# A change to a kernel

A Trainium2 kernel in raw Bass. Each change is traced through the code before it is run; then its result is given, and at the end why.

## The inputs

From the reference program:

~~~python
kernel_name = 'mk_perceiver_d1_seqx_r4_6f04aa'
~~~

The reference program's inputs, by name, type and shape:

~~~text
x: float32 [1, 128, 1024]
ctx_4096: float32 [1, 12544, 1024]
L0_xattn_Wq: float32 [1024, 1024]
L0_xattn_Wk: float32 [1024, 256]
L0_xattn_Wv: float32 [1024, 256]
L0_xattn_Wo: float32 [1024, 1024]
L0_attn_Lambda_ri: float32 [64, 2]
L0_attn_p_ri: float32 [64, 2]
L0_attn_q_ri: float32 [64, 2]
L0_attn_Vc_ri: float32 [64, 64, 2]
L0_attn_Ct_ri: float32 [1, 64, 2]
L0_attn_Bp: float32 [64, 1]
L0_attn_D: float32 [1]
L0_attn_log_step: float32 [1]
L0_ffn_weight_quantized: float32 [1024, 1024]
L0_ffn_x_scale: float32 []
L0_ffn_bias: float32 [1024]
~~~

## The kernel

This version passes the check below. Parts that the changes do not touch are left out, as marked.

~~~python
from contextlib import ExitStack
import numpy as np
import concourse.bass as bass
from concourse import mybir
F32 = mybir.dt.float32
F32R = mybir.dt.float32r
ALU = mybir.AluOpType
ACT = mybir.ActivationFunctionType
AX = mybir.AxisListType
P = 128
DIM = 1024
CH = DIM // P
HEADS, KV_HEADS, HD = 32, 8, 32
REP = HEADS // KV_HEADS
KV = KV_HEADS * HD
SK = 12544
BLK = 256
TPB = BLK // P
NB = SK // BLK
UA = 2
UB = 2
PEELED = 6
STATES = 64
QMAX = 127.0
ROUND = 1.5 * 2.0 ** 23
SCALE = HD ** -0.5
FILLS = CH // 2
ROWS_B = 3 * HD + 2
assert NB * BLK == SK and (NB - PEELED - 1) % UA == 0 and (NB - 1) % UB == 0 and PEELED % UA == 0
PIECES = [[(0, 2, 0), (2, 2, 1), (4, 1, 2), (5, 2, 0), (7, 2, 1), (9, 1, 2), (10, 2, 0), (12, 2, 1), (14, 1, 2),
# ... lines 31 to 33 left out
NP = len(PIECES[0])
AHEAD = 3
SLOTS = TPB * KV_HEADS
DVE_RUNS = [[(0, 2), (2, 2), (4, 2), (8, 2), (10, 2), (12, 2)],
            [(0, 2), (2, 3), (5, 3), (8, 2), (10, 3), (13, 3)]]
NR = len(DVE_RUNS[0])
PE_SLOTS = [6, 7, 14, 15]
def piece_of(slot, odd):
    return next(k for k, (first, n, _) in enumerate(PIECES[odd]) if first <= slot < first + n)
def run_of(slot, odd):
    return max(k for k, (first, _) in enumerate(DVE_RUNS[odd]) if first <= slot)
def since_last_use(k, odd):
    both = [p[2] for p in PIECES[1 - odd]] + [p[2] for p in PIECES[odd]]
    at = NP + k
    return next(d for d in range(1, at + 1) if both[at - d] == both[at])
def build(nc, x, ctxt, wq, wk, wv, wo, lam, p_ri, q_ri, vc, ct, bp, dskip, log_step, wf, x_scale, bias,
          trig_lines, trig_parts, out):
    kt_dram = nc.dram_tensor("kt_dram", (NB, 2, 2, P, BLK), F32, kind="Internal").ap()
    v_dram = nc.dram_tensor("v_dram", (NB, P, TPB * KV), F32, kind="Internal").ap()
    kpad = nc.dram_tensor("kpad", (P + DIM,), F32, kind="Internal")
    with ExitStack() as top:
        def on(stack, name, shape, dt=F32):
            return stack.enter_context(nc.sbuf_tensor(name, shape, dt))
        def bank(stack, name, cols):
            return stack.enter_context(nc.psum_tensor(name, [P, cols], F32))
        def sem(name):
            return top.enter_context(nc.semaphore(name))
        xs = on(top, "xs", [P, DIM])
        hn = on(top, "hn", [P, DIM])
        qstack = on(top, "qstack", [P, HEADS * P], F32R)
# ... lines 64 to 107 left out
        with ExitStack() as sa:
            wkv_hi = on(sa, "wkv_hi", [P, CH, 2 * KV], F32R)
            wkv_lo = on(sa, "wkv_lo", [P, CH, 2 * KV], F32R)
            wkv = on(sa, "wkv", [P, CH, 2 * KV])
            cin = [on(sa, f"cin{i}", [P, TPB, DIM]) for i in range(2)]
            k_hi = [on(sa, f"k_hi{i}", [P, 2, BLK], F32R) for i in range(2)]
            k_lo = [on(sa, f"k_lo{i}", [P, 2, BLK], F32R) for i in range(2)]
            v_out = [on(sa, f"v_out{i}", [P, TPB * KV]) for i in range(2)]
            qbd = on(sa, "qbd", [P, 2, 4, REP * P], F32R)
            mxb = [on(sa, f"mxb{i}", [P, HEADS]) for i in range(2)]
            c_hi = [on(sa, f"c_hi{i}", [P, CH, BLK], F32R) for i in range(2)]
            c_lo = [on(sa, f"c_lo{i}", [P, CH, BLK], F32R) for i in range(2)]
            tps = [bank(sa, f"tps{i}", 512) for i in range(2)]
            kps = bank(sa, "kps", 512)
            vps = bank(sa, "vps", 512)
            sps = [bank(sa, f"sps{i}", 1024) for i in range(2)]
        with ExitStack() as sb:
            prob = on(sb, "prob", [P, SLOTS * 512])
            lacc = on(sb, "lacc", [P, KV_HEADS * 512])
            wos = on(sb, "wos", [P, 2, REP, DIM])
            wfs = on(sb, "wfs", [P, CH, DIM])
            lpart = on(sb, "lpart", [P, 512])
            po = bank(sb, "po", 1024)
            sc = [bank(sb, "sc0", 1024), bank(sb, "sc1", 1024), bank(sb, "sc2", 512)]
            lps = bank(sb, "lps", 512)
        d_x, d_wq, d_small, d_lines = sem("d_x"), sem("d_wq"), sem("d_small"), sem("d_lines")
        d_wkv = [sem(f"d_wkv{i}") for i in range(4)]
        d_ctx = [sem(f"d_ctx{i}") for i in range(2)]
        d_ko = [sem(f"d_ko{i}") for i in range(2)]
        d_vo = [sem(f"d_vo{i}") for i in range(2)]
        d_kv = [sem(f"d_kv{i}") for i in range(UB)]
        d_m, d_z, d_kp, d_g, d_out = sem("d_m"), sem("d_z"), sem("d_kp"), sem("d_g"), sem("d_out")
        d_wo, d_wf, d_fin = sem("d_wo"), sem("d_wf"), sem("d_fin")
        identity, consts = sem("identity"), sem("consts")
        norm_chain = sem("norm_chain")
        var_ready, std_ready = sem("var_ready"), sem("std_ready")
        pool_chain = sem("pool_chain")
        w_hi_done, w_lo_done = sem("w_hi_done"), sem("w_lo_done")
        h_ready, hT_filled, hT_ready = sem("h_ready"), sem("hT_filled"), sem("hT_ready")
        q_filled, q_hi_done, qbd_zero, qbd_done, q_done = (sem("q_filled"), sem("q_hi_done"), sem("qbd_zero"),
                                                          sem("qbd_done"), sem("q_done"))
        t_filled, c_hi_done, c_lo_done = sem("t_filled"), sem("c_hi_done"), sem("c_lo_done")
        k_filled, k_hi_done, k_lo_done = sem("k_filled"), sem("k_hi_done"), sem("k_lo_done")
# ... lines 151 to 161 left out
        l_filled, attn_done, tail_mm, tail_v, tail_a = (sem("l_filled"), sem("attn_done"), sem("tail_mm"),
                                                        sem("tail_v"), sem("tail_a"))
        def block_ctx(b):
            return ctxt[0].rearrange("(b p t) d -> b p t d", p=P, t=TPB)[b]
        def weight_part(t, s):
            return t[:, 4 * (s % 2):4 * (s % 2) + 4, KV * (s // 2):KV * (s // 2) + KV]
        def sweep_a_loop(eng, step):
            with eng.Fori(0, (NB - PEELED - 1) // UA) as i:
                for j in range(UA):
                    step(i * UA + (PEELED + j), i + PEELED // UA, j)
        ONE_BEHIND = [[(-1, g)] for g in range(8)]
        NONE = [[] for _ in range(8)]
        TWO_BLOCKS = [[(-2, 2 * g), (-2, 2 * g + 1)] for g in range(4)] + [[(-1, 2 * g), (-1, 2 * g + 1)] for g in range(4)]
        CATCH_UP = [[(-1, 2 * g), (-1, 2 * g + 1)] for g in range(4)] + [[(0, 2 * g), (0, 2 * g + 1)] for g in range(4)]
        FILL_AFTER = {1: 0, 3: 1, 4: 2, 6: 3}
        block = top.enter_context(nc.Block())
        @block.sync
        def _(sp):
            sp.dma_start(xs[:, :], x[0]).then_inc(d_x, 16)
            for b in range(2):
                sp.dma_start(cin[b][:, :, :], block_ctx(b)).then_inc(d_ctx[b], 16)
            sp.wait_ge(w_lo_done, 4)
            sp.dma_start(wkv[:, :, :], wq.rearrange("(c p) n -> p c n", p=P)[:, :, DIM // 2:]).then_inc(d_wq, 16)
            sp.wait_ge(consts, 1)
            sp.dma_start(kpad.ap()[0:P].rearrange("(a n) -> a n", a=1), zrow[:, :]).then_inc(d_z, 16)
            def store(b, par):
                sp.wait_ge(k_lo_done, b + 1)
                sp.dma_start(kt_dram[b, 0].rearrange("h p t -> p h t"), k_hi[par][:, :, :].bitcast(F32))\
                  .then_inc(d_ko[par], 16)
                sp.dma_start(kt_dram[b, 1].rearrange("h p t -> p h t"), k_lo[par][:, :, :].bitcast(F32))\
                  .then_inc(d_ko[par], 16)
                sp.wait_ge(v_done, b + 1)
                sp.dma_start(v_dram[b], v_out[par][:, :]).then_inc(d_vo[par], 16)
            def step(b, turn, par):
                sp.wait_ge(t_filled, FILLS * (b + 1))
                sp.dma_start(cin[par][:, :, :], block_ctx(b + 2)).then_inc(d_ctx[par], 16)
                store(b, par)
            def load_kv(b, par):
                for r, part in enumerate((0, 1, 0)):
                    sp.dma_start(kst[par][HD * r:HD * r + HD, :, :].bitcast(F32),
                                 kt_dram[b, part].rearrange("h (g d) t -> d (h g) t", d=HD)).then_inc(d_kv[par], 16)
                sp.dma_start(vst[par][:, :, :], v_dram[b].rearrange("p (t n) -> p t n", t=TPB)).then_inc(d_kv[par], 16)
            for b in range(PEELED):
                step(b, b // UA, b % UA)
            with sp.Fori(0, (NB - PEELED - 3) // UA) as i:
                for j in range(UA):
                    step(i * UA + (PEELED + j), None, j)
            step(NB - 3, None, 0)
            store(NB - 2, 1)
            sp.wait_ge(kst_ones, UB)
            for par in range(2):
# ... lines 213 to 218 left out
            for part in range(2):
                r = 3 * HD + part
                sp.dma_start(qstack[r:r + 1, :].bitcast(F32), mneg[:, part, :].bitcast(F32)).then_inc(d_m, 16)
            sp.wait_ge(d_ko[0], 32 * ((NB + 1) // 2))
            sp.wait_ge(d_vo[0], 16 * ((NB + 1) // 2))
            for r in range(4):
                for a in range(2):
                    sp.dma_start(wos[HD * r:HD * r + HD, a, :, :],
                                 wo.rearrange("(a r h d) n -> a r d h n", a=2, r=4, h=REP)[a, r]).then_inc(d_wo, 16)
            sp.dma_start(wfs[:, :, :], wf.rearrange("(c p) n -> p c n", p=P)).then_inc(d_wf, 16)
            sp.dma_start(biasb[:, :], bias.partition_broadcast(P)).then_inc(d_fin, 16)
# ... lines 230 to 232 left out
            sp.wait_ge(d_kp, 16)
            sp.dma_start(gt[:, :], bass.AP(tensor=kpad, offset=1, ap=[[1, P], [1, DIM]])).then_inc(d_g, 16)
            with sp.Fori(0, (NB - 1) // UB - 1) as i:
                for j in range(UB):
# ... lines 237 to 241 left out
            sp.wait_ge(tail_v, TV_OUT)
            sp.dma_start(out[0], hn[:, :]).then_inc(d_out, 16)
            sp.wait_ge(d_out, 16)
        @block.gpsimd
        def _(pool):
            links = [0]
            def link(ins):
                links[0] += 1
                ins.then_inc(pool_chain, 1)
                pool.wait_ge(pool_chain, links[0])
# ... lines 252 to 266 left out
            pool.dma_start(parts[:, :], trig_parts).then_inc(d_lines, 16)
            pool.memset(qbd[:, :, :, :].bitcast(F32), 0.0).then_inc(qbd_zero, 1)
            pool.memset(ones[:, :], 1.0).then_inc(consts, 1)
            pool.memset(warm[:, :], 1.0).then_inc(consts, 1)
            TT, TS, STT = pool.tensor_tensor, pool.tensor_scalar, pool.scalar_tensor_tensor
# ... lines 272 to 295 left out
            def xs_(t, ri):
                return bass.AP(tensor=t, offset=ri, ap=[[4, STATES], [2, 2], [0, 2]])
            def ys_(t, ri):
                return bass.AP(tensor=t, offset=ri, ap=[[4, STATES], [0, 2], [2, 2]])
            def k22(ap):
                return ap.rearrange("p (a b) -> p a b", a=2)
# ... lines 302 to 309 left out
            link(pool.tensor_copy(v2a, v1i))
            TS(v2b, v1r, -1.0, None, ALU.mult).then_inc(s4_w, 1)
            pool.wait_ge(cau_copied, 1)
            br, bn = parts[:, 0:8], parts[:, 8:16]
            def g(n, w=8):
                return g1[:, n, 0:w]
            def k_of(k, ri):
                return cau[:, :, 4 * ri + k]
            def cmul(xr, xi, yr, yi, outr, outi, conj_y=False):
                link(TT(g(10), xr, yr, ALU.mult))
                link(TT(g(11), xi, yi, ALU.mult))
                link(TT(outr, g(10), g(11), ALU.add if conj_y else ALU.subtract))
                link(TT(g(10), xi, yr, ALU.mult))
                link(TT(g(11), xr, yi, ALU.mult))
                link(TT(outi, g(10), g(11), ALU.subtract if conj_y else ALU.add))
# ... lines 325 to 337 left out
            def at_(n):
                return bass.AP(tensor=g1, offset=16 * n, ap=[[192, P], [0, 8], [1, 8]])
# ... lines 340 to 349 left out
            TT(be2[:, :, :, 0:1], be[:, :, :, 0:1], be[:, :, :, 1:2], ALU.add).then_inc(s4_b, 1)
            pool.wait_ge(q_filled, 1)
            pool.wait_ge(s4_b, 1)
            for n, t in enumerate(kst):
                pool.memset(t[3 * HD:, :, :].bitcast(F32), 1.0).then_inc(kst_ones, 1)
                pool.wait_ge(kst_ones, n + 1)
        @block.scalar
        def _(act):
            for n, w in enumerate((wk, wv)):
                for half in range(2):
                    cs = slice(half * CH // 2, (half + 1) * CH // 2)
                    act.dma_start(wkv[:, cs, KV * n:KV * n + KV], w.rearrange("(c p) n -> p c n", p=P)[:, cs, :])\
                       .then_inc(d_wkv[2 * n + half], 16)
            act.dma_start(wqs[:, :, :], wq.rearrange("(c p) n -> p c n", p=P)[:, :, 0:DIM // 2]).then_inc(d_wq, 16)
            def square_root(n):
                act.wait_ge(var_ready, n)
                act.activation(rstd[:, :], rstd[:, :], ACT.Sqrt).then_inc(std_ready, 1)
            def fill_hi(b, f, par):
                act.wait_ge(t_filled, FILLS * b + f + 1)
                act.activation(c_hi[par][:, 2 * f:2 * f + 2, :].rearrange("p c t -> p (c t)"), tps[f % 2][:, :],
                               ACT.Copy).then_inc(c_hi_done, 1)
            square_root(1)
            fill_hi(0, 0, 0)
            fill_hi(0, 1, 0)
            act.wait_ge(hT_filled, 1)
            act.activation(hT[:, :, :].rearrange("p c t -> p (c t)"), sps[1][:, :], ACT.Copy).then_inc(hT_ready, 1)
            for s in range(4):
                act.wait_ge(d_wkv[s], 16)
                act.activation(weight_part(wkv_hi, s), weight_part(wkv, s), ACT.Copy).then_inc(w_hi_done, 1)
                if s < 2:
                    fill_hi(0, 2 + s, 0)
            act.wait_ge(d_small, 16 * 9)
            act.activation(s4e[:, 0:1], s4n[:, 3:4], ACT.Exp, scale=-1.0).then_inc(step_exp, 1)
            def step(b, turn, par, last=False):
                nxt = 1 - par
                if not last:
                    fill_hi(b + 1, 0, nxt)
                    fill_hi(b + 1, 1, nxt)
                act.wait_ge(k_filled, b + 1)
                if not (isinstance(b, int) and b < 2):
                    act.wait_ge(s_filled, (b - 1) * KV_HEADS)
                    act.wait_ge(d_ko[par], 32 * turn)
                act.activation(k_hi[par][:, :, :].rearrange("p h t -> p (h t)"), kps[:, :], ACT.Copy)\
                   .then_inc(k_hi_done, 1)
                if not last:
                    fill_hi(b + 1, 2, nxt)
                    fill_hi(b + 1, 3, nxt)
                act.wait_ge(v_filled, b + 1)
                if not (isinstance(b, int) and b < 2):
                    act.wait_ge(d_vo[par], 16 * turn)
                act.activation(v_out[par][:, :], vps[:, :], ACT.Copy).then_inc(v_done, 1)
            step(0, 0, 0)
            act.wait_ge(q_filled, 1)
            for rows in range(2):
                for r in range(REP):
                    act.activation(
                        qstack[HD * rows:HD * rows + HD, :].rearrange("d (g r q) -> d g r q", g=KV_HEADS, r=REP)[:, :, r, :],
                        sps[0][HD * r:HD * r + HD, :].rearrange("d (g q) -> d g q", g=KV_HEADS),
                        ACT.Copy).then_inc(q_hi_done, 1)
            for b in range(1, PEELED):
                step(b, b // UA, b % UA)
            sweep_a_loop(act, step)
            step(NB - 1, (NB - 1) // UA, 0, last=True)
            act.wait_ge(ker_filled, 1)
            act.activation(ksb[:, :], kps[:, 0:8], ACT.Copy).then_inc(ker_done, 1)
            def exps(b, odd, first=False):
                for k, (slot, n, buf) in enumerate(PIECES[odd]):
                    act.wait_ge(sc_filled, b * NP + (k + 1))
                    if not first:
                        last = slot + n - 1
                        on_pe = odd and any(slot <= s <= last for s in PE_SLOTS)
                        act.wait_ge(pv_done, b * 4 + (0 if on_pe else last // 4 + 1 - 4))
                        act.wait_ge(sum_done, b * NR + (run_of(last, 1 - odd) + 1 - NR))
                    act.activation(prob[:, 512 * slot:512 * (slot + n)], sc[buf][:, 0:512 * n], ACT.Exp, scale=SCALE)\
                       .then_inc(exp_done, 1)
            exps(0, 0, first=True)
            with act.Fori(0, (NB - 1) // UB) as i:
                for j in range(UB):
                    exps(i * UB + (1 + j), (1 + j) % 2)
            act.wait_ge(pv_done, 4 * NB)
            act.activation(lpart[2 * HD:, :], lps[0:2 * HD, :], ACT.Copy).then_inc(lps_moved, 1)
            act.wait_ge(consts, 3)
            act.activation(warm[:, :], warm[:, :], ACT.Sqrt)
            for n, need in ((1, 2), (2, 4)):
                square_root(n + 1)
                act.wait_ge(tail_mm, need)
                act.activation(aT[:, :, :].rearrange("p c t -> p (c t)"), sc[1][:, :], ACT.Copy).then_inc(tail_a, 1)
        @block.tensor
        def _(pe):
            def fill(b, f, turn, par):
                if f == 0:
                    pe.wait_ge(d_ctx[par], 16 * (turn + 1))
                if not (isinstance(b, int) and b == 0 and f < 2):
                    pe.wait_ge(c_lo_done, b * FILLS + (f - 1))
                for c in range(2):
                    for t in range(TPB):
                        last = pe.transpose(tps[f % 2][:, BLK * c + P * t:BLK * c + P * t + P],
                                            cin[par][:, t, P * (2 * f + c):P * (2 * f + c + 1)], ident[:, :])
                last.then_inc(t_filled, 1)
            def proj(b, seg, par):
                if seg == 0 and not (isinstance(b, int) and b == 0):
                    pe.wait_ge(k_lo_done, b)
                if seg == 4 and not (isinstance(b, int) and b == 0):
                    pe.wait_ge(v_done, b)
                if seg < 2:
                    pe.wait_ge(c_lo_done, b * FILLS + 2 * (seg + 1))
                if isinstance(b, int) and b == 0 and seg in (0, 1, 4, 5):
                    pe.wait_ge(w_lo_done, 2 * (seg // 4) + seg % 2 + 1)
                half = (seg // 2) % 2
                for c in range(4 * (seg % 2), 4 * (seg % 2) + 4):
                    if seg < 4:
                        cols = slice(P * half, P * half + P)
                        dst = kps[:, BLK * half:BLK * half + BLK]
                        ops = [(wkv_hi[:, c, cols], c_hi[par][:, c, :]), (wkv_hi[:, c, cols], c_lo[par][:, c, :]),
                               (wkv_lo[:, c, cols], c_hi[par][:, c, :])]
                    else:
                        rows = slice(P * half, P * half + P)
                        dst = vps[:, KV * half:KV * half + KV]
                        ops = [(c_hi[par][:, c, rows], wkv_hi[:, c, KV:]), (c_hi[par][:, c, rows], wkv_lo[:, c, KV:]),
                               (c_lo[par][:, c, rows], wkv_hi[:, c, KV:])]
                    for n, (stationary, moving) in enumerate(ops):
                        last = pe.matmul(dst, stationary, moving, start=(c == 0 and n == 0), stop=(c == CH - 1 and n == 2))
                if seg == 3:
                    last.then_inc(k_filled, 1)
                if seg == 7:
                    last.then_inc(v_filled, 1)
            def score(b, g, par, early=False):
                if g == 0:
                    pe.wait_ge(k_hi_done, b + 1)
                if not (early and g < 2):
                    pe.wait_ge(s_maxed, b * KV_HEADS + (g - 1))
                for r in range(REP):
                    last = pe.matmul(sps[g % 2][:, BLK * r:BLK * r + BLK], qbd[:, g // 4, g % 4, P * r:P * r + P],
                                     k_hi[par][:, g // 4, :], start=True, stop=True)
                last.then_inc(s_filled, 1)
            def step(b, turn, par, scores=ONE_BEHIND, last=False, after_cau=False):
                nxt = 1 - par
                for seg in range(8):
                    proj(b, seg, par)
                    if after_cau and seg == 1:
                        pe.wait_ge(cau_copied, 1)
                    for back, g in scores[seg]:
                        score(b + back, g, (par + back) % 2, early=isinstance(b, int) and b + back == 0)
                    if not last and seg in FILL_AFTER:
                        fill(b + 1, FILL_AFTER[seg], turn + par, nxt)
            pe.wait_ge(identity, 1)
            fill(0, 0, 0, 0)
            fill(0, 1, 0, 0)
            pe.wait_ge(h_ready, 1)
            for c in range(CH):
                last = pe.transpose(sps[1][:, P * c:P * c + P], hn[:, P * c:P * c + P], ident[:, :])
            last.then_inc(hT_filled, 1)
            fill(0, 2, 0, 0)
            fill(0, 3, 0, 0)
            step(0, 0, 0, scores=NONE)
            pe.wait_ge(hT_ready, 1)
            pe.wait_ge(d_wq, 32)
            for j in range(CH):
                w = (wqs, wkv)[j // 4]
                for c in range(CH):
                    last = pe.matmul(sps[0][:, P * j:P * j + P], w[:, c, P * (j % 4):P * (j % 4) + P], hT[:, c, :],
                                     start=(c == 0), stop=(c == CH - 1))
            last.then_inc(q_filled, 1)
            step(1, 0, 1, scores=NONE)
            pe.wait_ge(qbd_done, 4)
            pe.wait_ge(q_done, 4)
            pe.wait_ge(q_hi_done, 2 * REP)
            step(2, 1, 0, scores=TWO_BLOCKS)
            step(3, 1, 1)
            step(4, 2, 0)
            pe.wait_ge(s4_w, 1)
            pe.wait_ge(s_maxed, 4 * KV_HEADS)
            for a in range(CH):
                for ri in range(2):
                    last = pe.matmul(sps[1][:, 8 * a:8 * a + 8], s4w[:, ri, P * a:P * a + P], s4v[:, ri, :],
                                     start=(ri == 0), stop=(ri == 1))
            last.then_inc(cau_filled, 1)
            step(5, 2, 1, after_cau=True)
            sweep_a_loop(pe, step)
            step(NB - 1, (NB - 1) // UA, 0, scores=CATCH_UP, last=True)
            pe.wait_ge(s4_b, 1)
            pe.wait_ge(k_lo_done, NB)
# ... lines 532 to 537 left out
            pe.transpose(tps[0][0:HEADS, 0:P], mrun[:, :], ident[:, :]).then_inc(mT_filled, 1)
            pe.wait_ge(m_done, 1)
            pe.wait_ge(ker_done, 1)
            pe.wait_ge(v_done, NB)
            pe.wait_ge(consts, 3)
            pe.wait_ge(d_m, 32)
            def piece_scores(b, k, odd, turn, first=False):
                slot, n, buf = PIECES[odd][k]
                if k == 0:
                    pe.wait_ge(d_kv[odd], 64 * (turn + 1))
                if not (first and k < 3):
                    pe.wait_ge(exp_done, b * NP + (k + 1 - since_last_use(k, odd)))
                for m in range(n):
                    t, g = (slot + m) // KV_HEADS, (slot + m) % KV_HEADS
                    last = pe.matmul(sc[buf][:, 512 * m:512 * m + 512], kst[odd][0:ROWS_B, g, P * t:P * t + P],
                                     qstack[0:ROWS_B, 512 * g:512 * g + 512], start=True, stop=True)
                last.then_inc(sc_filled, 1)
            def probs_values(b, quad, odd, first=False, last_block=False):
                pe.wait_ge(exp_done, b * NP + (piece_of(4 * quad + 3, odd) + 1))
                t, half = quad // 2, quad % 2
                flags = {"start": first and t == 0, "stop": last_block and t == TPB - 1, "skip_group_check": True}
                for g4 in range(4):
                    g, at = 4 * half + g4, 512 * (4 * quad + g4)
                    last = pe.matmul(po[HD * g4:HD * g4 + HD, 512 * half:512 * half + 512],
                                     vst[odd][:, t, HD * g:HD * g + HD], prob[:, at:at + 512], **flags)
                if quad == 3 and not odd:
                    for n, slot in enumerate(PE_SLOTS):
                        last = pe.matmul(lps[HD * n:HD * n + HD, :], ones[:, :], prob[:, 512 * slot:512 * slot + 512],
                                         start=first, stop=False, skip_group_check=True)
                last.then_inc(pv_done, 1)
            def step_b(b, odd, turn_next, first=False, last=False):
                for k in range(NP):
                    if k + AHEAD < NP:
                        piece_scores(b, k + AHEAD, odd, None, first=first)
                    elif not last:
                        piece_scores(b + 1, k + AHEAD - NP, 1 - odd, turn_next)
                    for quad in range(4):
                        if piece_of(4 * quad + 3, odd) == k:
                            probs_values(b, quad, odd, first=first, last_block=last)
# ... lines 577 to 625 left out
        def _(dve):
            links, norms = [0], [0]
            def link(ins):
                links[0] += 1
                ins.then_inc(norm_chain, 1)
                dve.wait_ge(norm_chain, links[0])
            def chunks(t, reverse=False):
                v = t[:, :].rearrange("p (c i) -> p c i", c=CH)
                return v[:, :, ::-1] if reverse else v
            def layer_norm(dst, src, reverse=False):
                for k in range(2):
                    last = dve.bn_stats(stats[:, k, :], src[:, 512 * k:512 * k + 512])
                link(last)
                link(dve.bn_aggr(mv[:, :], stats[:, :, :].rearrange("p a b -> p (a b)")))
                norms[0] += 1
                dve.tensor_scalar(rstd[:, :], mv[:, 1:2], 1e-5, None, ALU.add).then_inc(var_ready, 1)
                dve.wait_ge(std_ready, norms[0])
                link(dve.reciprocal(rstd[:, :], rstd[:, :]))
                return dve.tensor_scalar(chunks(dst, reverse), chunks(src), mv[:, 0:1], rstd[:, 0:1], ALU.subtract, ALU.mult)
            dve.memset(mrun[:, :], -3.0e38)
            dve.wait_ge(d_x, 16)
            layer_norm(hn, xs).then_inc(h_ready, 1)
            def fill_lo(b, f, par):
                dve.wait_ge(c_hi_done, b * FILLS + (f + 1))
                dve.tensor_tensor(c_lo[par][:, 2 * f:2 * f + 2, :].rearrange("p c t -> p (c t)"), tps[f % 2][:, :],
                                  c_hi[par][:, 2 * f:2 * f + 2, :].rearrange("p c t -> p (c t)").bitcast(F32),
                                  ALU.subtract).then_inc(c_lo_done, 1)
            fill_lo(0, 0, 0)
            fill_lo(0, 1, 0)
            for s in range(4):
                dve.wait_ge(w_hi_done, s + 1)
                dve.tensor_tensor(weight_part(wkv_lo, s), weight_part(wkv, s), weight_part(wkv_hi, s).bitcast(F32),
                                  ALU.subtract).then_inc(w_lo_done, 1)
                if s < 2:
                    fill_lo(0, 2 + s, 0)
            def quad_max(b, g, par):
                dve.wait_ge(s_filled, b * KV_HEADS + (g + 1))
                dve.tensor_reduce(mxb[par][:, REP * g:REP * g + REP],
                                  sps[g % 2][:, :].rearrange("p (r t) -> p r t", r=REP), AX.X, ALU.max)\
                   .then_inc(s_maxed, 1)
            def running(b, par):
                dve.wait_ge(s_maxed, (b + 1) * KV_HEADS)
                if not (isinstance(b, int) and b == 0):
                    dve.wait_ge(run_maxed, b)
                dve.tensor_tensor(mrun[:, :], mrun[:, :], mxb[par][:, :], ALU.max).then_inc(run_maxed, 1)
            def step(b, turn, par, scores=ONE_BEHIND, last=False, invert=False):
                nxt = 1 - par
                for seg in range(8):
                    if invert and seg % 2:
                        dve.wait_ge(s4_sq, 1)
                        cols = slice(DIM // 8 * (seg - 1), DIM // 8 * (seg + 1))
                        dve.reciprocal(s4m[:, 0, cols], s4m[:, 0, cols]).then_inc(s4_inv, 1)
                    if seg == 4:
                        dve.wait_ge(k_hi_done, b + 1)
                        if not (isinstance(b, int) and b < 2):
                            dve.wait_ge(d_ko[par], 32 * turn)
                        dve.tensor_tensor(k_lo[par][:, :, :].rearrange("p h t -> p (h t)"), kps[:, :],
                                          k_hi[par][:, :, :].rearrange("p h t -> p (h t)").bitcast(F32),
                                          ALU.subtract).then_inc(k_lo_done, 1)
                    for back, g in scores[seg]:
                        quad_max(b + back, g, (par + back) % 2)
                        if g == KV_HEADS - 1:
                            running(b + back, (par + back) % 2)
                    if not last and seg in FILL_AFTER:
                        fill_lo(b + 1, FILL_AFTER[seg], nxt)
            step(0, 0, 0, scores=NONE)
            dve.wait_ge(d_small, 16 * 9)
            link(dve.tensor_tensor(vcb[:, :, :], vcs[:, :, :],
                                   bass.AP(tensor=bps, offset=0, ap=[[STATES, STATES], [1, STATES], [0, 2]]), ALU.mult))
            dve.tensor_reduce(s4y[:, 0:2], vcb[:, :, :].rearrange("p m r -> p r m"), AX.X, ALU.add).then_inc(b_ready, 1)
            link(dve.tensor_scalar(stp[:, :], xsc[:, :], 1e-8, 1.0 / QMAX, ALU.max, ALU.mult))
            link(dve.reciprocal(stp_inv[:, :], stp[:, :]))
            dve.wait_ge(q_hi_done, REP)
            dve.wait_ge(qbd_zero, 1)
            for g4 in range(4):
                dve.tensor_copy(qbd[HD * g4:HD * g4 + HD, :, g4, :],
                                qstack[0:HD, :].rearrange("d (a g n) -> d a g n", a=2, g=4)[:, :, g4, :])\
                   .then_inc(qbd_done, 1)
            def query_lo(r):
                dve.tensor_tensor(
                    qstack[2 * HD:3 * HD, :].rearrange("d (g r q) -> d g r q", g=KV_HEADS, r=REP)[:, :, r, :],
                    sps[0][HD * r:HD * r + HD, :].rearrange("d (g q) -> d g q", g=KV_HEADS),
                    qstack[0:HD, :].bitcast(F32).rearrange("d (g r q) -> d g r q", g=KV_HEADS, r=REP)[:, :, r, :],
                    ALU.subtract).then_inc(q_done, 1)
            step(1, 0, 1, scores=NONE)
            dve.wait_ge(q_hi_done, 2 * REP)
            for r in range(REP):
                query_lo(r)
            step(2, 1, 0, scores=TWO_BLOCKS)
            step(3, 1, 1, invert=True)
            step(4, 2, 0)
            dve.wait_ge(cau_filled, 1)
            dve.tensor_copy(cau[:, :, :].rearrange("p a k -> p (a k)"), sps[1][:, 0:64]).then_inc(cau_copied, 1)
            step(5, 2, 1)
            dve.wait_ge(s4_sq, 2)
            dve.reciprocal(g1[:, 8, 0:8], g1[:, 8, 0:8]).then_inc(s4_inv, 1)
            sweep_a_loop(dve, step)
            step(NB - 1, (NB - 1) // UA, 0, scores=CATCH_UP, last=True)
            dve.wait_ge(mT_filled, 1)
            dve.tensor_scalar(mneg[:, 0, :], tps[0][0:HEADS, 0:P], -1.0, None, ALU.mult).then_inc(m_hi_done, 1)
            dve.wait_ge(m_hi_done, 1)
            dve.scalar_tensor_tensor(out=mneg[:, 1, :], in0=tps[0][0:HEADS, 0:P], scalar=-1.0,
                                     in1=mneg[:, 0, :].bitcast(F32), op0=ALU.mult, op1=ALU.subtract).then_inc(m_done, 1)
            def sums(b, odd, first=False):
                for k, (slot, n) in enumerate(DVE_RUNS[odd]):
                    at = 512 * (slot % KV_HEADS)
                    acc = lacc[:, at:at + 512 * n]
                    new = prob[:, 512 * slot:512 * (slot + n)]
                    dve.wait_ge(exp_done, b * NP + (piece_of(slot + n - 1, odd) + 1))
                    if first and k == 0:
                        dve.memset(lacc[:, 512 * 6:], 0.0).then_inc(lacc_zero, 1)
                    if first and slot < KV_HEADS:
# ... lines 738 to 746 left out
            for half in range(2):
                dve.wait_ge(l_filled, half + 1)
                dve.wait_ge(pv_done, 4 * NB)
                cols = slice(512 * half, 512 * half + 512)
# ... lines 751 to 758 left out
            link(dve.tensor_tensor(xb[:, :], sc[1][:, :], xs[:, :], ALU.add))
            layer_norm(hn, xb, reverse=True).then_inc(tail_v, 1)
            dve.wait_ge(tail_v, TV_U)
            link(dve.scalar_tensor_tensor(out=chunks(xb), in0=chunks(hn, True), scalar=dsk[:, 0:1], in1=chunks(xb),
# ... lines 763 to 767 left out
            link(dve.tensor_scalar(hn[:, :], hn[:, :], ROUND, QMAX, ALU.subtract, ALU.min))
            dve.tensor_scalar(hn[:, :], hn[:, :], -QMAX, stp[:, 0:1], ALU.max, ALU.mult).then_inc(tail_v, 1)
            dve.wait_ge(d_fin, 16)
            link(dve.tensor_tensor(xb[:, :], xb[:, :], biasb[:, :], ALU.add))
            dve.wait_ge(tail_mm, 5)
            dve.tensor_tensor(hn[:, :], po[:, :], xb[:, :], ALU.add).then_inc(tail_v, 1)
TV_U, TV_Q, TV_OUT = 1, 2, 3
NAMES = ['x', 'ctx_4096', 'L0_xattn_Wq', 'L0_xattn_Wk', 'L0_xattn_Wv', 'L0_xattn_Wo', 'L0_attn_Lambda_ri',
         'L0_attn_p_ri', 'L0_attn_q_ri', 'L0_attn_Vc_ri', 'L0_attn_Ct_ri', 'L0_attn_Bp', 'L0_attn_D',
         'L0_attn_log_step', 'L0_ffn_weight_quantized', 'L0_ffn_x_scale', 'L0_ffn_bias']
def trig_tables():
    n = np.arange(DIM)
    c, s = np.cos(2 * np.pi * n / DIM), np.sin(2 * np.pi * n / DIM)
    lines = np.stack([1 - c, 1 + c, s])
    a, pp, r = np.arange(8), np.arange(P), np.arange(8)
    l = P * a[None, :] + pp[:, None]
    tw = 2 * np.pi * l[:, None, :] * r[None, :, None] / DIM
    dft = 2 * np.pi * pp[:, None] * np.arange(P)[None, :] / P
    parts = np.concatenate([1 + c[l], s[l], np.cos(tw).reshape(P, 64), np.sin(tw).reshape(P, 64),
                            2 * np.cos(dft) / DIM, -2 * np.sin(dft) / DIM], axis=1)
    return lines.astype(np.float32), parts.astype(np.float32)
def kernel(**inputs):
# ... lines 790 to 795 left out
    for name, a in given:
        arrays[f"in_{name}"] = a
        args.append(nc.dram_tensor(f"in_{name}", a.shape, mybir.dt.from_np(a.dtype), kind="ExternalInput").ap())
    args.append(nc.dram_tensor("out_0", (1, P, DIM), F32, kind="ExternalOutput").ap())
# ... lines 800 to 803 left out
~~~

## The check

Each version is built for the chip and then run in the instruction-level simulator with its race detector on. The run must end, and the outputs must be finite and agree with the reference within bounds. A version can fail by a data race, a semaphore race, a deadlock, NaN or inf, wrong values, a read of memory that it has not written, or a refusal by the build. The simulator fills memory that was never written with NaN and refuses most reads of bytes that still belong to an earlier tile.

## Change 1, to the kernel above

~~~diff
--- before.py
+++ after.py
@@ -130,6 +130,7 @@
             po = bank(sb, "po", 1024)
             sc = [bank(sb, "sc0", 1024), bank(sb, "sc1", 1024), bank(sb, "sc2", 512)]
             lps = bank(sb, "lps", 512)
+        d_first = sem("d_first")
         d_x, d_wq, d_small, d_lines = sem("d_x"), sem("d_wq"), sem("d_small"), sem("d_lines")
         d_wkv = [sem(f"d_wkv{i}") for i in range(4)]
         d_ctx = [sem(f"d_ctx{i}") for i in range(2)]
@@ -177,9 +178,11 @@
         block = top.enter_context(nc.Block())
         @block.sync
         def _(sp):
+            half = DIM // 2
+            sp.dma_start(cin[0][:, :, 0:half], block_ctx(0)[:, :, 0:half]).then_inc(d_first, 16)
+            sp.dma_start(cin[0][:, :, half:], block_ctx(0)[:, :, half:]).then_inc(d_ctx[0], 16)
+            sp.dma_start(cin[1][:, :, :], block_ctx(1)).then_inc(d_ctx[1], 16)
             sp.dma_start(xs[:, :], x[0]).then_inc(d_x, 16)
-            for b in range(2):
-                sp.dma_start(cin[b][:, :, :], block_ctx(b)).then_inc(d_ctx[b], 16)
             sp.wait_ge(w_lo_done, 4)
             sp.dma_start(wkv[:, :, :], wq.rearrange("(c p) n -> p c n", p=P)[:, :, DIM // 2:]).then_inc(d_wq, 16)
             sp.wait_ge(consts, 1)
@@ -368,19 +371,17 @@
                 act.wait_ge(t_filled, FILLS * b + f + 1)
                 act.activation(c_hi[par][:, 2 * f:2 * f + 2, :].rearrange("p c t -> p (c t)"), tps[f % 2][:, :],
                                ACT.Copy).then_inc(c_hi_done, 1)
-            square_root(1)
             fill_hi(0, 0, 0)
             fill_hi(0, 1, 0)
-            act.wait_ge(hT_filled, 1)
-            act.activation(hT[:, :, :].rearrange("p c t -> p (c t)"), sps[1][:, :], ACT.Copy).then_inc(hT_ready, 1)
             for s in range(4):
                 act.wait_ge(d_wkv[s], 16)
                 act.activation(weight_part(wkv_hi, s), weight_part(wkv, s), ACT.Copy).then_inc(w_hi_done, 1)
                 if s < 2:
                     fill_hi(0, 2 + s, 0)
+            square_root(1)
             act.wait_ge(d_small, 16 * 9)
             act.activation(s4e[:, 0:1], s4n[:, 3:4], ACT.Exp, scale=-1.0).then_inc(step_exp, 1)
-            def step(b, turn, par, last=False):
+            def step(b, turn, par, last=False, queries=False):
                 nxt = 1 - par
                 if not last:
                     fill_hi(b + 1, 0, nxt)
@@ -391,6 +392,9 @@
                     act.wait_ge(d_ko[par], 32 * turn)
                 act.activation(k_hi[par][:, :, :].rearrange("p h t -> p (h t)"), kps[:, :], ACT.Copy)\
                    .then_inc(k_hi_done, 1)
+                if queries:
+                    act.wait_ge(q_filled, 1)
+                    query_hi(0)
                 if not last:
                     fill_hi(b + 1, 2, nxt)
                     fill_hi(b + 1, 3, nxt)
@@ -398,15 +402,18 @@
                 if not (isinstance(b, int) and b < 2):
                     act.wait_ge(d_vo[par], 16 * turn)
                 act.activation(v_out[par][:, :], vps[:, :], ACT.Copy).then_inc(v_done, 1)
-            step(0, 0, 0)
-            act.wait_ge(q_filled, 1)
-            for rows in range(2):
+            def query_hi(rows):
                 for r in range(REP):
                     act.activation(
                         qstack[HD * rows:HD * rows + HD, :].rearrange("d (g r q) -> d g r q", g=KV_HEADS, r=REP)[:, :, r, :],
                         sps[0][HD * r:HD * r + HD, :].rearrange("d (g q) -> d g q", g=KV_HEADS),
                         ACT.Copy).then_inc(q_hi_done, 1)
-            for b in range(1, PEELED):
+            step(0, 0, 0)
+            act.wait_ge(hT_filled, 1)
+            act.activation(hT[:, :, :].rearrange("p c t -> p (c t)"), sps[1][:, :], ACT.Copy).then_inc(hT_ready, 1)
+            step(1, 0, 1, queries=True)
+            query_hi(1)
+            for b in range(2, PEELED):
                 step(b, b // UA, b % UA)
             sweep_a_loop(act, step)
             step(NB - 1, (NB - 1) // UA, 0, last=True)
@@ -437,7 +444,10 @@
         @block.tensor
         def _(pe):
             def fill(b, f, turn, par):
-                if f == 0:
+                first = isinstance(b, int) and b == 0
+                if first and f == 0:
+                    pe.wait_ge(d_first, 16)
+                if f == 2 * first:
                     pe.wait_ge(d_ctx[par], 16 * (turn + 1))
                 if not (isinstance(b, int) and b == 0 and f < 2):
                     pe.wait_ge(c_lo_done, b * FILLS + (f - 1))
@@ -482,9 +492,11 @@
                     last = pe.matmul(sps[g % 2][:, BLK * r:BLK * r + BLK], qbd[:, g // 4, g % 4, P * r:P * r + P],
                                      k_hi[par][:, g // 4, :], start=True, stop=True)
                 last.then_inc(s_filled, 1)
-            def step(b, turn, par, scores=ONE_BEHIND, last=False, after_cau=False):
+            def step(b, turn, par, scores=ONE_BEHIND, last=False, after_cau=False, queries=False):
                 nxt = 1 - par
                 for seg in range(8):
+                    if queries and seg == 4:
+                        project_queries()
                     proj(b, seg, par)
                     if after_cau and seg == 1:
                         pe.wait_ge(cau_copied, 1)
@@ -492,25 +504,26 @@
                         score(b + back, g, (par + back) % 2, early=isinstance(b, int) and b + back == 0)
                     if not last and seg in FILL_AFTER:
                         fill(b + 1, FILL_AFTER[seg], turn + par, nxt)
+            def project_queries():
+                pe.wait_ge(hT_ready, 1)
+                pe.wait_ge(d_wq, 32)
+                for j in range(CH):
+                    w = (wqs, wkv)[j // 4]
+                    for c in range(CH):
+                        last = pe.matmul(sps[0][:, P * j:P * j + P], w[:, c, P * (j % 4):P * (j % 4) + P], hT[:, c, :],
+                                         start=(c == 0), stop=(c == CH - 1))
+                last.then_inc(q_filled, 1)
             pe.wait_ge(identity, 1)
             fill(0, 0, 0, 0)
             fill(0, 1, 0, 0)
+            fill(0, 2, 0, 0)
+            fill(0, 3, 0, 0)
+            step(0, 0, 0, scores=NONE)
             pe.wait_ge(h_ready, 1)
             for c in range(CH):
                 last = pe.transpose(sps[1][:, P * c:P * c + P], hn[:, P * c:P * c + P], ident[:, :])
             last.then_inc(hT_filled, 1)
-            fill(0, 2, 0, 0)
-            fill(0, 3, 0, 0)
-            step(0, 0, 0, scores=NONE)
-            pe.wait_ge(hT_ready, 1)
-            pe.wait_ge(d_wq, 32)
-            for j in range(CH):
-                w = (wqs, wkv)[j // 4]
-                for c in range(CH):
-                    last = pe.matmul(sps[0][:, P * j:P * j + P], w[:, c, P * (j % 4):P * (j % 4) + P], hT[:, c, :],
-                                     start=(c == 0), stop=(c == CH - 1))
-            last.then_inc(q_filled, 1)
-            step(1, 0, 1, scores=NONE)
+            step(1, 0, 1, scores=NONE, queries=True)
             pe.wait_ge(qbd_done, 4)
             pe.wait_ge(q_done, 4)
             pe.wait_ge(q_hi_done, 2 * REP)
@@ -643,8 +656,6 @@
                 link(dve.reciprocal(rstd[:, :], rstd[:, :]))
                 return dve.tensor_scalar(chunks(dst, reverse), chunks(src), mv[:, 0:1], rstd[:, 0:1], ALU.subtract, ALU.mult)
             dve.memset(mrun[:, :], -3.0e38)
-            dve.wait_ge(d_x, 16)
-            layer_norm(hn, xs).then_inc(h_ready, 1)
             def fill_lo(b, f, par):
                 dve.wait_ge(c_hi_done, b * FILLS + (f + 1))
                 dve.tensor_tensor(c_lo[par][:, 2 * f:2 * f + 2, :].rearrange("p c t -> p (c t)"), tps[f % 2][:, :],
@@ -658,6 +669,8 @@
                                   ALU.subtract).then_inc(w_lo_done, 1)
                 if s < 2:
                     fill_lo(0, 2 + s, 0)
+            dve.wait_ge(d_x, 16)
+            layer_norm(hn, xs).then_inc(h_ready, 1)
             def quad_max(b, g, par):
                 dve.wait_ge(s_filled, b * KV_HEADS + (g + 1))
                 dve.tensor_reduce(mxb[par][:, REP * g:REP * g + REP],
@@ -668,7 +681,7 @@
                 if not (isinstance(b, int) and b == 0):
                     dve.wait_ge(run_maxed, b)
                 dve.tensor_tensor(mrun[:, :], mrun[:, :], mxb[par][:, :], ALU.max).then_inc(run_maxed, 1)
-            def step(b, turn, par, scores=ONE_BEHIND, last=False, invert=False):
+            def step(b, turn, par, scores=ONE_BEHIND, last=False, invert=False, queries=None):
                 nxt = 1 - par
                 for seg in range(8):
                     if invert and seg % 2:
@@ -686,6 +699,8 @@
                         quad_max(b + back, g, (par + back) % 2)
                         if g == KV_HEADS - 1:
                             running(b + back, (par + back) % 2)
+                    if queries and seg == 6:
+                        queries()
                     if not last and seg in FILL_AFTER:
                         fill_lo(b + 1, FILL_AFTER[seg], nxt)
             step(0, 0, 0, scores=NONE)
@@ -695,22 +710,22 @@
             dve.tensor_reduce(s4y[:, 0:2], vcb[:, :, :].rearrange("p m r -> p r m"), AX.X, ALU.add).then_inc(b_ready, 1)
             link(dve.tensor_scalar(stp[:, :], xsc[:, :], 1e-8, 1.0 / QMAX, ALU.max, ALU.mult))
             link(dve.reciprocal(stp_inv[:, :], stp[:, :]))
-            dve.wait_ge(q_hi_done, REP)
-            dve.wait_ge(qbd_zero, 1)
-            for g4 in range(4):
-                dve.tensor_copy(qbd[HD * g4:HD * g4 + HD, :, g4, :],
-                                qstack[0:HD, :].rearrange("d (a g n) -> d a g n", a=2, g=4)[:, :, g4, :])\
-                   .then_inc(qbd_done, 1)
             def query_lo(r):
                 dve.tensor_tensor(
                     qstack[2 * HD:3 * HD, :].rearrange("d (g r q) -> d g r q", g=KV_HEADS, r=REP)[:, :, r, :],
                     sps[0][HD * r:HD * r + HD, :].rearrange("d (g q) -> d g q", g=KV_HEADS),
                     qstack[0:HD, :].bitcast(F32).rearrange("d (g r q) -> d g r q", g=KV_HEADS, r=REP)[:, :, r, :],
                     ALU.subtract).then_inc(q_done, 1)
-            step(1, 0, 1, scores=NONE)
-            dve.wait_ge(q_hi_done, 2 * REP)
-            for r in range(REP):
-                query_lo(r)
+            def queries_ready():
+                dve.wait_ge(q_hi_done, REP)
+                dve.wait_ge(qbd_zero, 1)
+                for g4 in range(4):
+                    dve.tensor_copy(qbd[HD * g4:HD * g4 + HD, :, g4, :],
+                                    qstack[0:HD, :].rearrange("d (a g n) -> d a g n", a=2, g=4)[:, :, g4, :])\
+                       .then_inc(qbd_done, 1)
+                for r in range(REP):
+                    query_lo(r)
+            step(1, 0, 1, scores=NONE, queries=queries_ready)
             step(2, 1, 0, scores=TWO_BLOCKS)
             step(3, 1, 1, invert=True)
             step(4, 2, 0)
~~~

### Trace

1. Hunks in diff order.
 - Semaphore `d_first` is added.
 - sync: `cin[0]` is loaded in two column halves (`d_first`, `d_ctx[0]`), then `cin[1]`, then `xs`.
 - scalar prologue: `square_root(1)` moves after the weight loop, and the `hT` copy from `sps[1]` moves after `step(0)`.
 - scalar `step` gets `queries`: wait `q_filled`, `query_hi(0)` after the `k_hi` copy. `query_hi(1)` runs after `step(1)`.
 - tensor `fill`: the waits for block 0 change. Projection of the queries (`sps[0]`, `q_filled`) moves before seg 4 of step 1, and the transposes of `hn` (`sps[1]`) move after step 0.
 - vector: the layer norm moves after the weight loop. The `qbd` copies and `query_lo` move into seg 6 of step 1, and a `q_hi_done` wait goes away.

2. Does each transpose read landed bytes of `cin[0]`? `first = isinstance(b, int) and b == 0`. For b=0, f=0 waits `d_first` 16 and reads columns 0..255; f=1 reads 256..511; both lie in half 0:512. At f=2, `2 * first` is 2, so `d_ctx[0]` 16 is waited before columns 512..1023. For b=1, `first` is False and f==0 waits `d_ctx[1]` 16. For b=2, turn 0+1 gives `d_ctx[0]` 32, met by the one full reload. In the loop b is no int, so `2 * False` is 0 as before. The reload of `cin[0]` waits `t_filled` 4, after both halves were consumed. Each increment of `d_ctx[0]` is met before the next DMA is issued, so the full-count rule for DMA semaphores holds. Last trip: block 48 still waits 16*(24+1)=400, from 25 loads. Closed.

3. Does the moved layer norm form a cycle? ACT order: fills of block 0, four weight copies, then `var_ready` 1. DVE order: four `fill_lo`, four `w_lo`, then `d_x`, `var_ready`, wait `std_ready` 1. ACT needs nothing from later DVE work there. PE fills f=2 and f=3 wait `c_lo_done` 1 and 2, both produced before the norm. PE step 0 does not wait `h_ready`. ACT goes on to `step_exp` and then step 0, whose `t_filled` 5 comes from PE seg 1. The sqrt on `rstd` is still between the two semaphore waits. No cycle.

4. `hn` and `sps[1]`: PE waits `h_ready` after step 0, then transposes eight chunks into `sps[1]`. ACT, after its step 0, waits `hT_filled` and copies. `project_queries` waits `hT_ready`, so scores in step 2 that overwrite `sps[1]` come after the copy. `d_wq` 32 needs both loads: `wqs` by ACT's queue, and `wkv` by SP after `w_lo_done` 4. SP's DMA of wq into `wkv` thus follows the readers of `wkv`. Ordered.

5. Step 1, waits by number. PE seg 0..3 ends with `k_filled` 2 and fills f=0,1 of block 2 (`c_lo_done` 7 and 8, both from DVE step 0). Then `project_queries` sets `q_filled`. ACT: `fill_hi(2,0)`, `fill_hi(2,1)`, `k_filled` 2, copy, `q_filled` 1, `query_hi(0)` giving `q_hi_done` 1..4, then `fill_hi(2,2)` on `t_filled` 11. PE fill(2,2) waits `c_lo_done` 9, which DVE gives at seg 1. DVE seg 4 needs `k_hi_done` 2, then `c_hi_done` 11. DVE seg 6 waits `q_hi_done` 4 and `qbd_zero`. PE fill(2,3) waits `c_lo_done` 10, given at DVE seg 3. Everything is satisfiable; no deadlock. The closures `query_hi` and `project_queries` are bound before the first call that uses them.

6. Operands of the moved query code: `query_hi(0)` writes qstack partitions 0..31; `query_lo` reads those and writes 64..95; `qbd` copies read 0..31. `query_hi(1)` writes 32..63. No SBUF bytes are shared between `query_hi(1)` and the DVE work. As data in SBUF, `q_hi_done` 4 suffices.

7. What about PSUM? Both read `sps[0][HD * r:HD * r + HD, :]`, a 1024-column fp32 tensor, 4096 bytes, two banks, one quadrant per r. Before, DVE did `dve.wait_ge(q_hi_done, 2 * REP)`, i.e. 8, ahead of `query_lo(r)`, so all eight ACT reads were complete. Now `queries_ready` waits only `q_hi_done` 4. Is there another chain from `query_hi(1)` to `query_lo`, or the reverse?

8. Forward chain sought: DVE `query_lo` increments only `q_done`, which PE waits after step 1 (`pe.wait_ge(q_done, 4)`). ACT's `query_hi(1)` waits nothing of its own. Before it ACT waited `t_filled` 11 and 12 and `v_filled` 2. `t_filled` 12 rests on `c_lo_done` 10, from DVE seg 3. `v_filled` 2 rests on proj seg 4..7, whose waits are `v_done` 1 only. None of these needs DVE seg 6. The DVE increment after the queries is `fill_lo(2,3)`, `c_lo_done` 12, which PE first needs in block 2. Reverse chain: DVE waits before `query_lo` are `q_hi_done` 4, `qbd_zero` and fills up to `c_hi_done` 11, none of which follows `query_hi(1)`. Both directions are open.

9. Do they overlap in time? After `q_hi_done` 4, DVE does four `qbd` copies of 1024 elements, then four reads of `sps[0]` with 1024 elements each, roughly a microsecond apiece. ACT in the same span does `fill_hi(2,2)`, `fill_hi(2,3)`, the v copy, then four reads of 1024. If PE finishes seg 7 promptly, `query_hi(1)` runs for some 4 us starting about 2 us in, and r=3 of ACT near r=0..1 of DVE. Equal r at once depends on the schedule, but nothing excludes it. The Trainium skill's PSUM page counts any two engines on one bank and quadrant as a collision, reads against reads included, with wrong data returned.

10. Remaining places. `sps[0]` is overwritten by scores in step 2 only after `q_done` 4 and `q_hi_done` 8. `qbd_done` 4 is waited too. Pool's `kst` memsets still wait `q_filled`. The left-out allocations cannot be judged for aliases.

11. Forecast: counts and buffers hold, and the values would be right in a model without collisions. The one open item is the pair of unordered PSUM reads of `sps[0]` by ACT (`query_hi(1)`) and DVE (`query_lo`), with the wait that kept them apart removed. A detector that treats a bank shared by two engines as a conflict would report it as a race. If it ignores read against read, the version would pass.

Verdict before the run: it fails with a data race (chance of passing: 30 in 100).

### Result

The version failed with a data race.

~~~text
PsumBankConflict: PSUM bank conflict (core 0): Activation READ(sps0) and the earlier DVE READ(sps0) both use PSUM bank 4, partitions 0-31, and nothing orders them: the earlier instruction is DVE instruction #33 and engine Activation is only synchronized with DVE instructions through #26.
Prior Instruction I-2962 : DVE TensorTensor out=[dt.float32r@qstack_set+262144:[[4096, 32], [512, 8], [1, 128]]] in=[dt.float32@sps0_set:[[1024, 32], [1, 1024]], dt.float32@qstack_set:[[4096, 32], [512, 8], [1, 128]]] op=AluOpType.subtract  update:S[q_done]++1
Current Instruction I-501 : ACT Activation out=[dt.float32r@qstack_set+131072:[[4096, 32], [512, 8], [1, 128]]] in=[dt.float32@sps0_set:[[1024, 32], [1, 1024]], 0, 1, 0] func=ActivationFunctionType.Copy  update:S[q_hi_done]++1
~~~

## Trying a fix

Steps 7 and 8 found it: DVE #33 is `query_lo(0)`, the Activation read is the first of `query_hi(1)`, both on bank 4, partitions 0-31. ACT knows DVE only through #26. ACT needs `q_done` 4 first; restoring DVE's `q_hi_done` 8 would stall its seg 6.

~~~diff
--- before.py
+++ after.py
@@ -413,4 +413,5 @@
             act.activation(hT[:, :, :].rearrange("p c t -> p (c t)"), sps[1][:, :], ACT.Copy).then_inc(hT_ready, 1)
             step(1, 0, 1, queries=True)
+            act.wait_ge(q_done, 4)
             query_hi(1)
             for b in range(2, PEELED):
~~~

All four `query_lo` reads now precede every read in `query_hi(1)`, for each quadrant. The new risk is a cycle, but DVE seg 6 needs only `q_hi_done` 4, `qbd_zero` and fills through `c_hi_done` 11, all issued by ACT before the new wait. PE seg 4 to 7 need nothing after it. What remains is a second conflict hidden behind the first, or an alias in left-out lines. Chance of passing: 88 in 100.

The patched version passed the check.

The run confirms that the new order closes the reported conflict and ends without a deadlock; the patched version was not run on a chip. The patch cures the fault and gives up the overlap of `query_hi(1)` with `query_lo`. DVE waiting `q_hi_done` 8 is the other place. The forecast errs: `qbd_zero` is from Pool (`pool.memset(qbd[:, :, :, :].bitcast(F32), 0.0)`), not ACT, and seg 6 also follows `k_hi_done` 2.

## Why change 1 failed

The deciding rule, in the message and the Trainium skill's PSUM page, is that two engines on one bank and quadrant need ordering, even read against read. Before the change, DVE's wait for `2 * REP` ahead of `query_lo` supplied it. That page measured status 1004 and wrong read data, so a chip run whose reads overlap is harmed (not run).

The trace in hindsight. Steps 7 and 8 decided it: the wait fell from 8 to 4, and no chain was found in either direction. Recounted: `c_lo_done` 7, 8, 9, 10 and 12, `t_filled` 11 and 12, `c_hi_done` 11, and 400 for block 48 from 25 loads all hold. The message's #26 agrees with step 8's `c_lo_done` 10 as ACT's last tie to DVE. Step 8's list of DVE waits leaves out `k_hi_done` 2, which ACT gives before `query_hi(1)`, so its finding stands. The result settles the doubt in steps 9 and 11: the detector does report read against read. The durations in step 9 were estimates, and the verdict does not need them. Step 10 left aliases in the left-out allocations open; the check of the patched version reported none.

To carry over. When work on one engine is moved or its wait is lowered or removed, check each PSUM bank and quadrant for the other engine's remaining accesses, reads included, even if the SBUF data dependency is satisfied.
